# A change to a kernel

A Trainium2 kernel in raw Bass. Each change is traced through the code before it is run; then its result is given, and at the end why.

## The inputs

From the reference program:

~~~python
kernel_name = 'mk_conv_attn_hybrid_d2_conv_nchw512_r2_37b21f'
~~~

The reference program's inputs, by name, type and shape:

~~~text
x: float32 [16, 256, 32, 32]
L0_conv_Wq: float32 [32, 256]
L0_conv_bq: float32 [32]
L0_conv_Wk: float32 [32, 256]
L0_conv_bk: float32 [32]
L0_conv_Wv: float32 [32, 256]
L0_conv_bv: float32 [32]
L0_conv_Wo: float32 [256, 32]
L0_conv_bo: float32 [256]
L0_conv_gamma: float32 [1]
L1_attn_K1_w: float32 [256, 256]
L1_attn_K1_b: float32 [256]
L1_attn_Q1_w: float32 [256, 256]
L1_attn_K2_w: float32 [256, 256]
L1_attn_K2_b: float32 [256]
L1_attn_Q2_w: float32 [256, 256]
L1_attn_V_w: float32 [256, 256]
L1_attn_lambda_q1: float32 [8, 1]
L1_attn_lambda_k1: float32 [8, 1]
L1_attn_lambda_q2: float32 [8, 1]
L1_attn_lambda_k2: float32 [8, 1]
L1_attn_gn_w: float32 [256]
L1_attn_gn_b: float32 [256]
L1_attn_out_w: float32 [256, 256]
L1_attn_out_b: float32 [256]
L1_ffn_router: float32 [256, 8]
L1_ffn_shared_gate: float32 [256, 128]
L1_ffn_shared_up: float32 [256, 128]
L1_ffn_shared_down: float32 [128, 256]
L1_ffn_W_gate: float32 [8, 256, 128]
L1_ffn_W_up: float32 [8, 256, 128]
L1_ffn_W_down: float32 [8, 128, 256]
~~~

## The kernel

This version passes the check below. Parts that the changes do not touch are left out, as marked.

~~~python
from contextlib import ExitStack
import numpy as np
import concourse.bass as bass
from concourse import mybir
F32 = mybir.dt.float32
F32R = mybir.dt.float32r
ACT = mybir.ActivationFunctionType
ALU = mybir.AluOpType
AX = mybir.AxisListType
P = 128
B, C, N = 16, 256, 1024
CT = C // P
NT = N // P
HALF = 512
NH = N // HALF
CR = 32
NR = N // P
HEADS, HD = 8, 32
UNITS = 2 * HEADS
SCALE = float(HD) ** -0.5
E, HID = 8, 128
NE = E + 1
CQ = 256
AUX = 96
KS = AUX + 2
NST, NP, NS = 3, 4, 2
PAIRS = NT // 2
GROUPS = 3
def sum_groups(u):
    return ((0, 1, 2), (3, 4, 5), (6, 7)) if u < UNITS - 1 else ((0, 1, 2), (3, 4, 5))
def alone(u):
    return () if u < UNITS - 1 else (6, 7)
ADDED = [u * NT + kt for u in range(UNITS) for group in sum_groups(u) for kt in group[1:]]
LN_EPS = 1e-5
W_QK = 0
W_V = W_QK + 4 * CT * C
W_O = W_V + CT * C
W_R = W_O + CT * C
W_GU = W_R + CT * E
W_DOWN = W_GU + NE * 2 * CT * HID
W_SEL = W_DOWN + NE * C
W_SPLIT = W_SEL + E
F_QKV = 0
F_WO = F_QKV + CT * 3 * CR
F_ID = F_WO + C
F_BLK = F_ID + P
F_IDX = F_BLK + P
F_VEC = F_IDX + NT * E
(V_BVK, V_BO, V_GAM, V_K1B, V_K2B, V_GNW, V_GNB, V_OUTB, V_LAM, V_BQ) = (
    0, 1, 3, 4, 6, 8, 10, 12, 14, 46)
F_ALL = F_VEC + V_BQ + CR
def adds(tile):
    u, kt = divmod(tile, NT)
    upto = max([kt] + [group[1] for group in sum_groups(u) if kt == group[0]])
    return sum(at <= u * NT + upto for at in ADDED)
def ones_after(u, pair):
    late = {2: ((u, 0),), 0: ((u - 1, 1),), 1: ((u - 1, 2),)}.get(pair, ())
    return [(v, g) for v, g in late if v >= 0]
AHEAD = NT + 4
PROJ_BESIDE = ((5, 1), (5, 2), (5, 3), (6, 0), (6, 1), (6, 2), (6, 3), (7, 0))
TURN_AT = (2 * NT - AHEAD) // 2 - 1
BACK_BANK = (0, 1, 4, 5)
SPARE = (4, 7)
def ring_order():
    before = [("proj", 0), ("proj", 1), ("proj", 2), ("score", 0, 0)]
# ... lines 66 to 78 left out
VALUES_BEHIND = {("score", 0, q): (q,) for q in range(6)}
VALUES_BEHIND["turn", 0] = (6, 7)
VALUE_BANK = (6, 7, 4, 5)
BEFORE, BESIDE = ring_order()
RING = BEFORE + [item for place in sorted(BESIDE) for item in BESIDE[place]]
RING_AT = {item: n for n, item in enumerate(RING)}
TAIL = UNITS * NT - AHEAD
LAST_EVEN = (len(RING) - 1) // 2 * 2
def exp_bank(k):
    return 2 if k >= TAIL and k % 2 else 4
SLOT_USES = [len(range(s, UNITS, NST)) for s in range(NST)]
STACK_DMAS, AUX_DMAS = 5, 2
PROJ_STEPS = 16
DVE_STEPS = 128
RECIP_AT, HEAD_AT = (4, 5), 7
RECIPS = len(RECIP_AT)
FIRST_STEPS = 10
NORM_AT = (UNITS - 1, 0)
TOKENS_AT, RESIDUAL_AT = 7, 15
def build(nc, x, w_split, w_full, out):
    ctx = ExitStack()
    with ctx:
        def sb(name, shape, dt=F32):
            return ctx.enter_context(nc.sbuf_tensor(name, shape, dt))
        def sem(name):
            return ctx.enter_context(nc.semaphore(name))
# ... lines 105 to 111 left out
        res = sb("residual", [P, CT, N])
# ... lines 113 to 148 left out
        ps = ctx.enter_context(nc.psum_tensor("psum", [P, 8, HALF], F32))
        def wide(slot):
            return ps[:, 2 - 2 * slot:4 - 2 * slot, :]
        def ident():
            return wf[:, F_ID:F_ID + P]
        def vec(c, n=1, rows=P):
            return wf[0:rows, F_VEC + c:F_VEC + c + n]
        def conv_small(c):
            return small[0:CR, 32 + c:33 + c]
# ... lines 158 to 162 left out
        step = sem("dve_step")
        q_full, q_ready, vk_full, vk_ready = sem("conv_q_filled"), sem("conv_q_ready"), sem("conv_vk_filled"), sem("conv_vk_ready")
        kt_in, a_full, a_max, a_exp = sem("conv_keys_in"), sem("conv_scores_filled"), sem("conv_max"), sem("conv_exp")
        a_rec, a_ready, a2_full, a2_ready = sem("conv_recip"), sem("conv_probs_ready"), sem("conv_wo_filled"), sem("conv_wo_ready")
        c_full = sem("conv_filled")
        t_full, t_var, t_sd, t_rs = sem("tokens_filled"), sem("ln_var"), sem("ln_sd"), sem("ln_rstd")
        n_act, n_dve = sem("ln_normed_act"), sem("ln_normed_dve")
        back_full, back_hi, back_lo = sem("back_filled"), sem("back_hi"), sem("back_lo")
        v_full, v_ready = sem("v_filled"), sem("v_ready")
        ring_full, ring_free = sem("ring_filled"), sem("ring_free")
        proj_hi, k2_full, k2_low = sem("proj_hi"), sem("k2_filled"), sem("k2_low")
        stack_in = [sem(f"stack_in{s}") for s in range(NST)]
        aux_in = [sem(f"aux_in{s}") for s in range(NST)]
        st_full, p_ready, pv_done = sem("st_filled"), sem("probs_ready"), sem("pv_done")
        sum_pool, ones_done = sem("sum_by_pool"), sem("ones_done")
        o_free, oh_ready = sem("o_free"), sem("o_head_ready")
        o_in = [sem(f"o_in{s}") for s in range(2)]
        g_stat, g_full, g_var, g_sd, g_coef = sem("gn_stat"), sem("gn_filled"), sem("gn_var"), sem("gn_sd"), sem("gn_coefficients")
        on_ready, on_hi, on_lo = sem("on_ready"), sem("on_hi"), sem("on_lo")
        y1_full, y1_ready = sem("y1_filled"), sem("y1_ready")
        r_full, r_rows, r_z, r_exp, r_comb = sem("router_filled"), sem("router_rows"), sem("router_z"), sem("router_exp"), sem("combine_ready")
        cb_full, cb_row, cb_out = sem("combine_filled"), sem("combine_rows"), sem("combine_out")
        comb_rows = nc.dram_tensor("combine_rows_dram", (E, N), F32).ap()
        cb_in = [sem(f"combine_in{e}") for e in range(1, NE)]
        l_copied, l_stat, l_norm = sem("ln1_copied"), sem("ln1_stats"), sem("ln1_normed")
        res_in = sem("residual_in")
        f_read = sem("ffn_read")
        f_full, f_th, f_hid, f_hi, f_lo, f_down, f_out = (
            sem("ffn_filled"), sem("ffn_tanh"), sem("ffn_hidden"), sem("ffn_hidden_hi"), sem("ffn_hidden_lo"), sem("ffn_down"), sem("ffn_out"))
        block = ctx.enter_context(nc.Block())
        @block.sync
        def _(sp):
            sp.dma_start(wf[:, :], w_full).then_inc(full_in, 16)
            sp.dma_start(bqvk[0:CR], w_full[0:1, F_VEC + V_BQ:F_VEC + V_BQ + CR].rearrange("o c -> c o"), allow_slow_non_contiguous=True).then_inc(full_in, 16)
            sp.dma_start(bqvk[CR:3 * CR], w_full[0:2 * CR, F_VEC + V_BVK:F_VEC + V_BVK + 1],
                         allow_slow_non_contiguous=True).then_inc(full_in, 16)
            sp.dma_start(flat[:, 0:W_DOWN], w_split[:, 0:W_DOWN]).then_inc(raw_in, 16)
            sp.dma_start(raw_rest, w_split[:, W_DOWN:W_SPLIT]).then_inc(raw_in, 16)
            sp.dma_start(xin[:, :, :], x[0].rearrange("(t p) n -> p t n", p=P)).then_inc(x_in, 16)
            def load_keys(n):
                sp.wait_ge(vk_ready, n * NH + NH)
                sp.dma_start(kt_sb.rearrange("p r c -> p (r c)"), qvk_sb[2 * CR:3 * CR, :]
                             .rearrange("p (a n) -> p a n", a=4)).then_inc(kt_in, 16)
            load_keys(0)
            def batch(b, following):
# ... lines 208 to 236 left out
                def load_aux(u):
                    sp.wait_ge(ring_free, b * len(RING) + RING_AT["turn", u] + 1)
                    for part in range(2):
                        sp.dma_start(stack[AUX + part:AUX + part + 1, u % NST, 0, :].bitcast(F32)
                                     .rearrange("p (t n) -> p t n", t=NT),
                                     mrow[:, part, :].bitcast(F32)).then_inc(aux_in[u % NST], 16)
                def save_head(h):
                    sp.wait_ge(oh_ready, b * HEADS + h + 1)
                    for c in range(4 if h < HEADS - 1 else 2):
                        sp.dma_start(ocm[HD * (h % 4):HD * (h % 4) + HD, h // 4, c * CQ:(c + 1) * CQ],
                                     oh[HD * c:HD * c + HD, h % 2, :]).then_inc(o_in[h % 2], 16)
# ... lines 248 to 271 left out
                for half in range(NH):
                    sp.wait_ge(f_out, b * NH * CT + CT + CT * (half + 1))
                    cols = slice(half * HALF, (half + 1) * HALF)
                    sp.dma_start(out[b].rearrange("(t p) n -> p t n", p=P)[:, :, cols],
                                 last_out if half else res[:, :, cols]).then_inc(y_out[half], 16)
            with sp.Fori(0, B - 1) as b:
                batch(b, b + 1)
# ... lines 279 to 282 left out
        def _(pool):
# ... lines 284 to 286 left out
            with pool.Fori(0, B) as b:
                def add_head(h):
                    pool.wait_ge(o_free, b * UNITS + 2 * h + 2)
                    nc.gpsimd.tensor_tensor(oh[:, h % 2, :], oh[:, h % 2, :], ot[:, :],
                                            ALU.add).then_inc(oh_ready, 1)
                for u in range(UNITS):
                    for g, group in enumerate(sum_groups(u)):
                        n = u * GROUPS + g
                        total = psums[:, n % NS, :]
                        for kt in group[1:]:
# ... lines 297 to 302 left out
                            first = probs[:, (k - 1) % NP, :] if kt == group[1] else total
                            nc.gpsimd.tensor_tensor(total, first, probs[:, k % NP, :], ALU.add).then_inc(sum_pool, 1)
                        if g == 0 and u % 2 and u >= 3:
                            add_head((u - 3) // 2)
        @block.scalar
        def _(act):
# ... lines 309 to 314 left out
            def conv_vk(n, half):
                act.wait_ge(vk_full, n * NH + half + 1)
                nc.scalar.activation(qvk_sb[:, half * HALF:(half + 1) * HALF], ps[0:3 * CR, 2 + half, :],
                                     ACT.Identity, bias=bqvk).then_inc(vk_ready, 1)
            def conv_exp(n):
                act.wait_ge(a_max, n + 1)
                nc.scalar.activation(at_sb[:, 0, :], ps[0:CR, SPARE[0], C:C + CR], ACT.Exp, bias=conv_small(0),
                                     accum_out=conv_small(1)).then_inc(a_exp, 1)
# ... lines 323 to 326 left out
            def normalise(n):
                act.wait_ge(t_var, n * 2 + 2)
                nc.scalar.activation(small[:, 64:72], small[:, 56:64], ACT.Sqrt).then_inc(t_sd, 1)
                act.wait_ge(t_rs, n * 2 + 2)
                for k in (0, 2):
                    for tt in (2 * k, 2 * k + 1):
                        last = nc.scalar.activation(
                            xt[:, tt, :], ps[:, 4 + (k + 2) % 4, (tt % 2) * C:(tt % 2 + 1) * C], ACT.Identity,
                            bias=small[:, 80 + tt:81 + tt], scale=small[:, 72 + tt:73 + tt])
                    last.then_inc(n_act, 1)
            def copy_tokens(n, half):
                for k in range(2):
                    act.wait_ge(l_stat, n * 4 + 2 * half + k + 1)
                    nc.scalar.activation(xt[:, 4 * half + 2 * k:4 * half + 2 * k + 2, :],
                                         ps[:, SPARE[k], :].rearrange("p (t c) -> p t c", t=2),
                                         ACT.Copy).then_inc(l_copied, 1)
            def token_deviation(n):
                act.wait_ge(t_var, n * 2 + 1)
                nc.scalar.activation(small[:, 64:72], small[:, 56:64], ACT.Sqrt).then_inc(t_sd, 1)
            def normalise_tokens(n, half):
                act.wait_ge(t_rs, n * 2 + 1)
                act.wait_ge(l_copied, n * 4 + 4)
                for tt in range(4 * half, 4 * half + 4):
                    last = nc.scalar.activation(xt[:, tt, :], xt[:, tt, :], ACT.Identity,
                                                bias=small[:, 80 + tt:81 + tt], scale=small[:, 72 + tt:73 + tt])
                last.then_inc(l_norm, 1)
            def take_high(n, half):
                for k in range(2):
                    act.wait_ge(back_full, n * 8 + 2 * half + k + 1)
                    nc.scalar.activation(xh[:, k, half * HALF:(half + 1) * HALF], ps[:, SPARE[k], :],
                                         ACT.Copy).then_inc(back_hi, 1)
            def keep_residual(n, t):
                act.wait_ge(x_used, n * 4 + 4)
                nc.scalar.activation(res[:, t, :], xin[:, t, :], ACT.Copy).then_inc(res_in, 1)
            for t in range(CT):
                keep_residual(0, t)
# ... lines 363 to 369 left out
            with act.Fori(0, B) as b:
                def layer_norm():
                    for k in range(4):
                        act.wait_ge(back_full, b * 8 + 4 + k + 1)
                        cols = slice((k // 2) * HALF, (k // 2 + 1) * HALF)
                        nc.scalar.activation(xh[:, k % 2, cols], ps[:, BACK_BANK[k], :], ACT.Copy).then_inc(back_hi, 1)
                def take_projection(t, half, g, src):
                    dst = stage[:, 0, t, half * HALF:(half + 1) * HALF].bitcast(F32R)
                    if t % 2 == 0:
                        ins = nc.scalar.activation(dst, src, ACT.Copy, scale=SCALE)
                    else:
                        ins = nc.scalar.activation(dst, src, ACT.Identity, bias=vec((V_K1B, V_K2B)[t // 2] + g))
                    ins.then_inc(proj_hi, 1)
                def project(t):
                    act.wait_ge(ring_full, b * len(RING) + RING_AT["proj", t] + 1)
                    for half in range(NH):
                        take_projection(t, half, 0, wide(RING_AT["proj", t] % 2)[:, half, :])
                def project_part(t, half, g):
                    act.wait_ge(ring_full, b * len(RING) + RING_AT["part", t, half, g] + 1)
                    take_projection(t, half, g, wide(RING_AT["part", t, half, g] % 2)[:, 0, :])
                def copy_values(k):
                    act.wait_ge(v_full, b * 4 + k + 1)
                    nc.scalar.activation(vt[:, 2 * k:2 * k + 2, :],
                                         ps[:, VALUE_BANK[k], :].rearrange("p (t c) -> p t c", t=2),
                                         ACT.Copy).then_inc(v_ready, 1)
# ... lines 395 to 420 left out
                def norm_coefficients(t):
                    act.wait_ge(g_var, b * CT + t + 1)
                    nc.scalar.activation(small[:, 104 + t:105 + t], small[:, 102 + t:103 + t], ACT.Sqrt,
                                         bias=small[:, 111:112]).then_inc(g_sd, 1)
                    act.wait_ge(g_coef, b * CT + t + 1)
                def norm_heads(t, half, dst):
                    return nc.scalar.activation(dst[:, t, half * HALF:(half + 1) * HALF], ocm[:, t, half * HALF:(half + 1) * HALF],
                                                ACT.Identity, scale=small[:, 106 + t:107 + t], bias=small[:, 108 + t:109 + t])
                norm_coefficients(0)
                for s in range(2):
                    act.wait_ge(o_in[s], (b * (HEADS // 2) + HEADS // 4) * 4 * 16)
                for half in range(NH):
                    norm_heads(0, half, on_sb)
                    norm_heads(0, half, xh).then_inc(on_hi, 1)
                act.wait_ge(oh_ready, (b + 1) * HEADS)
                for c in (2, 3):
                    h = HEADS - 1
                    nc.scalar.dma_start(ocm[HD * (h % 4):HD * (h % 4) + HD, h // 4, c * CQ:(c + 1) * CQ],
                                        oh[HD * c:HD * c + HD, h % 2, :]).then_inc(o_in[h % 2], 16)
                norm_coefficients(1)
                for s in range(2):
                    act.wait_ge(o_in[s], (b + 1) * (HEADS // 2) * 4 * 16)
                for half in range(NH):
                    norm_heads(1, half, xh).then_inc(on_hi, 1)
                normalise(b)
                layer_norm()
                for half in range(NH):
                    conv_vk(b + 1, half)
                act.wait_ge(r_z, b + 1)
                nc.scalar.activation(route[:, 1, :], route[:, 0, :], ACT.Exp).then_inc(r_exp, 1)
                def hidden_hi(i):
                    act.wait_ge(f_hid, b * NH * NE + i + 1)
                    if i >= 2:
                        act.wait_ge(f_down, b * NH * NE + i - 1)
                    nc.scalar.activation(hh[:, i % 2, :], hid[:, i % 2, :], ACT.Copy).then_inc(f_hi, 1)
                for i in range(NH * NE):
                    half, e = divmod(i, NE)
                    last_one = i == NH * NE - 1
                    if last_one:
                        hidden_hi(i - 1)
                    act.wait_ge(f_full, b * NH * NE + i + 1)
                    if i >= 2:
                        act.wait_ge(f_hid, b * NH * NE + i - 1)
                    nc.scalar.activation(th[:, i % 2, :], ps[:, 2 + 3 * (i % 2), :], ACT.Tanh,
                                         scale=0.5).then_inc(f_th, 1)
                    if i == 1:
                        act.wait_ge(cb_full, b + 1)
                        nc.scalar.activation(comb_t, ps[0:E, 0:2, :].rearrange("p h n -> p (h n)"),
                                             ACT.Copy).then_inc(cb_row, 1)
                    if i and not last_one:
                        hidden_hi(i - 1)
                    if i == 3:
                        conv_exp(b + 1)
                    if i == 3:
                        nc.scalar.activation(last_out, res[:, :, HALF:N], ACT.Copy).then_inc(res_saved, 1)
                    if i in (RESIDUAL_AT, RESIDUAL_AT + 1):
                        if i == RESIDUAL_AT:
# ... lines 478 to 491 left out
        def _(dve):
# ... lines 493 to 495 left out
            for m in range(2):
                v.tensor_tensor(small[:, 8 * m:8 * m + 8], lam[:, m, 0, :], lam[:, m, 1, :],
                                ALU.mult).then_inc(setup_step, 1)
            v.tensor_scalar(gbo[:, :], vec(V_BO, 2), vec(V_GAM), None, ALU.mult).then_inc(setup, 1)
            dve.wait_ge(setup_step, 3)
            v.tensor_tensor(small[:, 40:48], small[:, 24:32], small[:, 16:24], ALU.subtract).then_inc(setup_step, 1)
            dve.wait_ge(setup_step, 4)
            v.tensor_scalar(nlam[:, :], small[:, 40:48], -0.2, None, ALU.add).then_inc(setup, 1)
            dve.wait_ge(setup, 4)
            v.tensor_tensor(wl[:, 0:W_DOWN], flat[:, 0:W_DOWN], wh[:, 0:W_DOWN], ALU.subtract).then_inc(setup, 1)
# ... lines 506 to 511 left out
            def conv_q(n):
                dve.wait_ge(q_full, n + 1)
                v.tensor_copy(qt_sb, ps[:, SPARE[0], 0:NR * CR].rearrange("p (r c) -> p r c", r=NR)).then_inc(q_ready, 1)
            def conv_max(n):
                dve.wait_ge(a_full, n + 1)
                v.tensor_reduce(conv_small(0), ps[0:CR, SPARE[0], C:C + CR], AX.X, ALU.max, negate=True).then_inc(a_max, 1)
            def conv_probs(n):
                dve.wait_ge(a_exp, n + 1)
                v.reciprocal(conv_small(2), conv_small(1)).then_inc(a_rec, 1)
                dve.wait_ge(a_rec, n + 1)
                v.tensor_scalar(at_sb[:, 1:5, :], at_sb[:, 0:1, :].broadcast_to([CR, 4, CR]), conv_small(2),
                                None, ALU.mult).then_inc(a_ready, 1)
            def conv_wo(n):
                dve.wait_ge(a2_full, n + 1)
                v.tensor_scalar(a2_sb, ps[CR:2 * CR, SPARE[1], 0:C], wf[CR:2 * CR, F_VEC + V_GAM:F_VEC + V_GAM + 1], None, ALU.mult).then_inc(a2_ready, 1)
            def residual(n, half):
                cols = slice(half * HALF, (half + 1) * HALF)
                for t in range(CT):
                    k = CT * half + t
                    dve.wait_ge(c_full, n * 4 + 1 + k)
                    v.scalar_tensor_tensor(xin[:, t, cols], ps[:, SPARE[t], :], gbo[:, t:t + 1], xin[:, t, cols],
                                           ALU.add, ALU.add).then_inc(x_used, 1)
            conv_q(0)
            conv_max(0)
# ... lines 536 to 540 left out
            def link_from(base, ins):
                taken[0] += 1
                ins.then_inc(step, 1)
                dve.wait_ge(step, base + taken[0])
            def token_statistics(n, half):
                for k in range(2):
                    dve.wait_ge(t_full, n * 8 + 2 * half + k + 1)
                    for q in range(2):
                        tt = 4 * half + 2 * k + q
                        ins = v.bn_stats(small[:, 112 + 6 * tt:118 + 6 * tt], ps[:, SPARE[k], q * C:(q + 1) * C])
                        if q == 0:
                            ins.then_inc(step, 1)
                            taken[0] += 1
                    ins.then_inc(l_stat, 1)
            def statistics(n, base):
                for k in range(4):
                    dve.wait_ge(t_full, n * 8 + 4 + k + 1)
                    for tt in (2 * k, 2 * k + 1):
                        v.bn_stats(small[:, 112 + 6 * (tt % 8):118 + 6 * (tt % 8)],
                                   ps[:, 4 + (k + 2) % 4, (tt % 2) * C:(tt % 2 + 1) * C]).then_inc(step, 1)
                        taken[0] += 1
                variance(base)
            def variance(base):
                dve.wait_ge(step, base + taken[0])
                even, odd = small[:, 113:160:6], small[:, 116:160:6]
                v.tensor_tensor(small[:, 88:96], even, odd, ALU.subtract).then_inc(step, 1)
                v.tensor_tensor(small[:, 48:56], small[:, 114:160:6], small[:, 117:160:6], ALU.add).then_inc(step, 1)
                taken[0] += 2
                link_from(base, v.tensor_tensor(small[:, 40:48], even, odd, ALU.add))
                v.scalar_tensor_tensor(small[:, 88:96], small[:, 88:96], 0.25, small[:, 88:96],
                                       ALU.mult, ALU.mult).then_inc(step, 1)
                taken[0] += 1
                link_from(base, v.tensor_scalar(small[:, 48:56], small[:, 48:56], 1.0 / C, LN_EPS, ALU.mult, ALU.add))
                v.tensor_tensor(small[:, 56:64], small[:, 48:56], small[:, 88:96], ALU.add).then_inc(t_var, 1)
            def deviation(n, i, base):
                dve.wait_ge(t_sd, n * 2 + i + 1)
                link_from(base, v.reciprocal(small[:, 72:80], small[:, 64:72]))
                v.scalar_tensor_tensor(small[:, 80:88], small[:, 40:48], -0.5, small[:, 72:80],
                                       ALU.mult, ALU.mult).then_inc(t_rs, 1)
            def normalise(n, base):
                deviation(n, 1, base)
                dve.wait_ge(t_rs, n * 2 + 2)
                for k in (1, 3):
                    for tt in (2 * k, 2 * k + 1):
                        last = v.tensor_scalar(xt[:, tt, :], ps[:, 4 + (k + 2) % 4, (tt % 2) * C:(tt % 2 + 1) * C],
                                               small[:, 72 + tt:73 + tt], small[:, 80 + tt:81 + tt],
                                               ALU.mult, ALU.add)
                    last.then_inc(n_dve, 1)
            def take_low(n, half):
                for k in range(2):
                    cols = slice(half * HALF, (half + 1) * HALF)
                    dve.wait_ge(back_hi, n * 8 + 2 * half + k + 1)
                    v.tensor_tensor(xl[:, k, cols], ps[:, SPARE[k], :], xh[:, k, cols], ALU.subtract).then_inc(back_lo, 1)
            for half in range(NH):
                token_statistics(0, half)
# ... lines 596 to 601 left out
            with dve.Fori(0, B) as b:
                taken[0] = 0
                base = b * DVE_STEPS + FIRST_STEPS
                def link(ins):
                    link_from(base, ins)
                def layer_norm():
                    for k in range(4):
                        cols = slice((k // 2) * HALF, (k // 2 + 1) * HALF)
                        dve.wait_ge(back_hi, b * 8 + 4 + k + 1)
                        v.tensor_tensor(xl[:, k % 2, cols], ps[:, BACK_BANK[k], :], xh[:, k % 2, cols],
                                        ALU.subtract).then_inc(back_lo, 1)
                def ring_step(item):
# ... lines 614 to 627 left out
                    elif item[0] == "score":
                        _, u, q = item
                        v.tensor_reduce(nm[:, u % 2, q:q + 1], flat_in, AX.X, ALU.max,
                                        negate=True).then_inc(ring_free, 1)
                    else:
                        u = item[1]
# ... lines 634 to 640 left out
                def sum_recips(u, part):
                    if part == 0:
                        dve.wait_ge(ones_done, b * UNITS * GROUPS + (u + 1) * GROUPS)
                        if u:
                            dve.wait_ge(o_free, b * UNITS + u)
                    cols = slice(part * CQ // RECIPS, (part + 1) * CQ // RECIPS)
                    taken[0] += 1
                    v.reciprocal(rec[:, cols], ps[:, 6 + u % 2, CQ + cols.start:CQ + cols.stop]).then_inc(step, 1)
                def head_out(u):
                    h, bank = u // 2, 6 + u % 2
                    dve.wait_ge(step, base + taken[0])
                    if u % 2 == 0:
                        if h >= 2:
                            dve.wait_ge(o_in[h % 2], (b * (HEADS // 2) + h // 2) * 4 * 16)
                        v.tensor_tensor(oh[:, h % 2, :], ps[:, bank, 0:CQ], rec[:, :], ALU.mult).then_inc(o_free, 1)
                    else:
                        if h:
                            dve.wait_ge(oh_ready, b * HEADS + h)
                        v.scalar_tensor_tensor(ot[:, :], ps[:, bank, 0:CQ], nlam[:, h:h + 1], rec[:, :],
                                               ALU.mult, ALU.mult).then_inc(o_free, 1)
                def head_statistics(h):
                    dve.wait_ge(oh_ready, b * HEADS + h + 1)
                    v.bn_stats(small[:, 112 + 6 * h:118 + 6 * h], oh[:, h % 2, :]).then_inc(step, 1)
                    taken[0] += 1
                def norm_sums(t):
                    dve.wait_ge(step, base + taken[0])
                    means = small[:, 113 + 24 * t:135 + 24 * t:3]
                    v.tensor_copy(small[:, 0:8], means).then_inc(step, 1)
                    taken[0] += 1
                    link(v.tensor_tensor(small[:, 40:48], means, means, ALU.mult))
                    link(v.scalar_tensor_tensor(small[:, 8:16], small[:, 114 + 24 * t:136 + 24 * t:3], 2.0 / CQ, small[:, 40:48],
                                                ALU.mult, ALU.add))
                    v.tensor_reduce(small[:, 88 + 4 * t:92 + 4 * t], small[:, 0:16].rearrange("p (a n) -> p a n", n=4), AX.X,
                                    ALU.add).then_inc(g_stat, 1)
                def norm_variance(t):
                    dve.wait_ge(g_full, b * CT + t + 1)
                    groups = ps[:, 4 * t, 0:4].rearrange("p (a s) -> p a s", s=2)
                    for side in range(2):
                        rows = slice(64 * side, 64 * side + 64)
                        v.tensor_copy(small[rows, 96 + 2 * t:98 + 2 * t], groups[rows, :, side]).then_inc(step, 1)
                        taken[0] += 1
                    dve.wait_ge(step, base + taken[0])
                    mean, square = small[:, 96 + 2 * t:97 + 2 * t], small[:, 97 + 2 * t:98 + 2 * t]
                    v.scalar_tensor_tensor(small[:, 102 + t:103 + t], mean, mean, square, ALU.mult, ALU.subtract,
                                           reverse1=True).then_inc(g_var, 1)
                def norm_rest(t):
                    scale, mean = small[:, 106 + t:107 + t], small[:, 96 + 2 * t:97 + 2 * t]
                    dve.wait_ge(g_sd, b * CT + t + 1)
                    link(v.reciprocal(scale, small[:, 104 + t:105 + t]))
                    link(v.tensor_tensor(scale, scale, vec(V_GNW + t), ALU.mult))
                    v.scalar_tensor_tensor(small[:, 108 + t:109 + t], mean, scale, vec(V_GNB + t), ALU.mult, ALU.subtract,
                                           reverse1=True).then_inc(g_coef, 1)
                    dve.wait_ge(g_coef, b * CT + t + 1)
                def norm_low(t, half):
                    cols = slice(half * HALF, (half + 1) * HALF)
                    dve.wait_ge(on_hi, b * NH * CT + NH * t + half + 1)
                    v.tensor_tensor(xl[:, t, cols], on_sb[:, t, cols], xh[:, t, cols],
                                    ALU.subtract).then_inc(on_lo, 1)
                def ahead_of_score(u, kt):
                    if u and kt == RECIP_AT[0]:
                        sum_recips(u - 1, 0)
                def beside_score(u, kt):
                    if u % 2 == 0 and u >= 4 and kt == 1:
                        head_statistics((u - 4) // 2)
                    if u and kt == RECIP_AT[1]:
                        sum_recips(u - 1, 1)
                    if u and kt == HEAD_AT:
                        head_out(u - 1)
                    if u == UNITS - 1 and kt == NT - 1:
                        head_statistics(HEADS - 2)
                def k2_low_part(half):
                    cols = slice(half * HALF, (half + 1) * HALF)
                    dve.wait_ge(proj_hi, b * PROJ_STEPS + 6 + half + 1)
                    v.scalar_tensor_tensor(stage[:, 1, 3, cols].bitcast(F32R), ps[:, 4 + half, :], vec(V_K2B),
                                           stage[:, 0, 3, cols], ALU.add, ALU.subtract).then_inc(k2_low, 1)
                for item in BEFORE:
                    ring_step(item)
# ... lines 718 to 740 left out
                head_out(UNITS - 1)
                dve.wait_ge(o_free, (b + 1) * UNITS)
                v.tensor_tensor(oh[:, (HEADS - 1) % 2, :], oh[:, (HEADS - 1) % 2, :], ot[:, :],
                                ALU.add).then_inc(oh_ready, 1)
                head_statistics(HEADS - 1)
                norm_sums(1)
                norm_low(0, 0)
                norm_variance(1)
                norm_rest(1)
                norm_low(0, 1)
                for s in range(2):
                    dve.wait_ge(o_in[s], (b + 1) * (HEADS // 2) * 4 * 16)
                for half in range(NH):
                    cols = slice(half * HALF, (half + 1) * HALF)
                    v.tensor_scalar(on_sb[:, 1, cols], ocm[:, 1, cols], small[:, 107:108],
                                    small[:, 109:110], ALU.mult, ALU.add).then_inc(on_ready, 1)
                    dve.wait_ge(on_ready, b * NH + half + 1)
                    norm_low(1, half)
                for k in range(4):
                    t, cols = k % 2, slice((k // 2) * HALF, (k // 2 + 1) * HALF)
                    if k == 0:
                        dve.wait_ge(res_in, b * CT + CT)
                    dve.wait_ge(y1_full, b * 4 + k + 1)
                    v.scalar_tensor_tensor(res[:, t, cols], ps[:, k, :], vec(V_OUTB + t), res[:, t, cols],
                                           ALU.add, ALU.add).then_inc(y1_ready, 1)
                statistics(b, base)
                normalise(b, base)
                layer_norm()
                def r3(i):
                    return route[:, i, :].rearrange("p (t e) -> p t e", t=NT)
                def wide8(col):
                    return small[:, col:col + NT].unsqueeze(2).broadcast_to([P, NT, E])
                dve.wait_ge(r_full, b * 2 + 1)
                v.tensor_copy(lrow, ps[:, 6:8, :].rearrange("p h n -> p (h n)")).then_inc(r_rows, 1)
                dve.wait_ge(r_full, b * 2 + 2)
                lg = ps[:, 7, 0:NT * E].rearrange("p (t e) -> p t e", t=NT)
                link(v.tensor_reduce(small[:, 0:8], lg, AX.X, ALU.max, negate=True))
                v.tensor_tensor(r3(0), lg, wide8(0), ALU.add).then_inc(r_z, 1)
                dve.wait_ge(r_exp, b + 1)
                link(v.tensor_reduce(small[:, 0:8], r3(1), AX.X, ALU.add))
                link(v.reciprocal(small[:, 8:16], small[:, 0:8]))
                link(v.tensor_tensor(r3(0), r3(1), wide8(8), ALU.mult))
                idx = wf[:, F_IDX:F_IDX + NT * E].rearrange("p (t e) -> p t e", t=NT)
# ... lines 784 to 795 left out
                def hidden_lo(i):
                    dve.wait_ge(f_hi, b * NH * NE + i + 1)
                    v.tensor_tensor(hl[:, i % 2, :], hid[:, i % 2, :], hh[:, i % 2, :], ALU.subtract).then_inc(f_lo, 1)
                def sum_out(half):
                    dve.wait_ge(f_down, b * NH * NE + (half + 1) * NE)
                    for t in range(CT):
                        cols = slice(half * HALF, (half + 1) * HALF)
                        onto = last_out[:, t, :] if half else res[:, t, cols]
                        v.tensor_tensor(onto, ps[:, t, :], onto, ALU.add).then_inc(f_out, 1)
                for i in range(NH * NE):
                    half, e = divmod(i, NE)
# ... lines 807 to 858 left out
        def _(pe):
            mm = nc.tensor.matmul
            def split_mm(dst, w, wn, act_cols, first=True, last=True):
                n, ins = 0, None
                for kt in range(CT):
                    for wt, xx in ((wh, xh), (wl, xh), (wh, xl)):
                        ins = mm(dst, wt[:, w + kt * wn[0]:w + kt * wn[0] + wn[1]], xx[:, kt, act_cols],
                                 start=(first and n == 0), stop=(last and n == 3 * CT - 1))
                        n += 1
                return ins
# ... lines 869 to 872 left out
            def conv_q(n):
                qr = qvk_sb[0:CR, :].rearrange("p (m r) -> p r m", r=NR)
                for r in range(NR):
                    last = nc.tensor.transpose(ps[:, SPARE[0], r * CR:(r + 1) * CR], qr[:, r, :],
                                               wf[0:CR, F_ID:F_ID + CR])
                last.then_inc(q_full, 1)
            def conv_vk(n, half):
                if half == 0:
                    pe.wait_ge(x_in, n * 16 + 16)
                for kt in range(CT):
                    last = mm(ps[0:3 * CR, 2 + half, :], wqvk[:, kt, :],
                              xin[:, kt, half * HALF:(half + 1) * HALF], start=(kt == 0), stop=(kt == CT - 1))
                last.then_inc(vk_full, 1)
            def conv_scores(n):
                pe.wait_ge(q_ready, n + 1)
                pe.wait_ge(kt_in, n * 16 + 16)
                for r in range(NR):
                    last = mm(ps[0:CR, SPARE[0], C:C + CR], qt_sb[:, r, :], kt_sb[:, r, :], start=(r == 0), stop=(r == NR - 1))
                last.then_inc(a_full, 1)
            def conv_wo(n):
                pe.wait_ge(a_ready, n + 1)
                mm(ps[:, SPARE[1], 0:C], at_sb[:, 1:5, :].rearrange("p a c -> p (a c)"), wf[0:CR, F_WO:F_WO + C],
                   start=True, stop=True).then_inc(a2_full, 1)
            def conv_last(n, half):
                for t in range(CT):
                    if half:
                        pe.wait_ge(x_used, n * 4 + t + 1)
                    elif t == 0:
                        pe.wait_ge(a2_ready, n + 1)
                    mm(ps[:, SPARE[t], :], a2_sb[:, t * P:(t + 1) * P],
                       qvk_sb[CR:2 * CR, half * HALF:(half + 1) * HALF], start=True, stop=True).then_inc(c_full, 1)
            def first_tokens(n, half):
                for k in range(2):
                    if half:
                        pe.wait_ge(l_copied, n * 4 + k + 1)
                    elif k == 0:
                        pe.wait_ge(x_used, n * 4 + 4)
                    for q in range(2):
                        tt = 4 * half + 2 * k + q
                        for ct in range(CT):
                            last = nc.tensor.transpose(ps[:, SPARE[k], q * C + ct * P:q * C + ct * P + P],
                                                       xin[:, ct, tt * P:(tt + 1) * P], ident())
                    last.then_inc(t_full, 1)
            def first_back(n, half):
                pe.wait_ge(l_norm, n * 2 + half + 1)
                for k in range(2):
                    if half:
                        pe.wait_ge(back_lo, n * 8 + k + 1)
                    for q in range(4):
                        tt = 4 * half + q
                        last = nc.tensor.transpose(ps[:, SPARE[k], q * P:(q + 1) * P], xt[:, tt, k * P:(k + 1) * P], ident())
                    last.then_inc(back_full, 1)
            def first_projection(n, half):
                pe.wait_ge(back_lo, n * 8 + 2 * half + 2)
                return split_mm(wide(0)[:, half, :], W_QK, (C, P), slice(half * HALF, (half + 1) * HALF))
            for half in range(NH):
                conv_vk(0, half)
            pe.wait_ge(vk_ready, NH)
            conv_q(0)
            conv_scores(0)
            conv_wo(0)
            for half in range(NH):
                conv_last(0, half)
            for half in range(NH):
                first_tokens(0, half)
            for half in range(NH):
                first_back(0, half)
            first_projection(0, 0)
            def tokens(n):
                for tt in range(NT):
                    if tt % 4 == 0:
                        pe.wait_ge(y1_ready, n * 4 + tt // 2 + 2)
                    for ct in range(CT):
                        last = nc.tensor.transpose(ps[:, 4 + (tt // 2 + 2) % 4, (tt % 2) * C + ct * P:(tt % 2) * C + ct * P + P],
                                                   res[:, ct, tt * P:(tt + 1) * P], ident())
                    if tt % 2:
                        last.then_inc(t_full, 1)
            def norm_groups(b, t):
                pe.wait_ge(g_stat, b * CT + t + 1)
                mm(ps[:, 4 * t, 0:4], wf[:, F_BLK:F_BLK + P], small[:, 88 + 4 * t:92 + 4 * t],
                   start=True, stop=True).then_inc(g_full, 1)
            def attention(b):
                def ring_step(item):
                    n = RING_AT[item]
                    if n >= 2:
                        pe.wait_ge(ring_free, b * len(RING) + n - 1)
                    slot = wide(n % 2)
                    if item[0] == "proj":
                        t = item[1]
                        if item[1] == 0:
# ... lines 963 to 965 left out
                        for half in range(NH) if item[1] else ():
                            last = split_mm(slot[:, half, :], W_QK + t * CT * C, (C, P),
                                            slice(half * HALF, (half + 1) * HALF))
                    elif item[0] == "part":
                        _, t, half, g = item
# ... lines 971 to 999 left out
                def ones_mm(u, tile, last):
                    for c in range(4):
                        ins = mm(ps[HD * c:HD * c + HD, 6 + u % 2, CQ:2 * CQ], ones[:, :],
                                 tile[:, c * CQ:(c + 1) * CQ], start=False, stop=last, skip_group_check=True)
                    return ins
                def add_up(u, g):
                    pe.wait_ge(sum_pool, b * len(ADDED) + adds(u * NT + sum_groups(u)[g][-1]))
                    ones_mm(u, psums[:, (u * GROUPS + g) % NS, :], g == len(sum_groups(u)) - 1).then_inc(ones_done, 1)
                def values(tt):
                    if tt in (4, 6):
                        pe.wait_ge(k2_low, b * NH + tt // 2 - 1)
                    n = 0
                    for kt in range(CT):
                        for xx, wt in ((xh, wh), (xh, wl), (xl, wh)):
                            last = mm(ps[:, VALUE_BANK[tt // 2], (tt % 2) * C:(tt % 2 + 1) * C], xx[:, kt, tt * P:(tt + 1) * P],
                                      wt[:, W_V + kt * C:W_V + (kt + 1) * C], start=(n == 0), stop=(n == 5))
                            n += 1
                    if tt % 2:
                        last.then_inc(v_full, 1)
                for item in BEFORE:
                    ring_step(item)
                    if item == ("proj", 2):
                        for half in range(NH):
                            split_mm(ps[:, 4 + half, :], W_QK + 3 * CT * C, (C, P),
                                     slice(half * HALF, (half + 1) * HALF)).then_inc(k2_full, 1)
                    for tt in VALUES_BEHIND.get(item, ()):
                        values(tt)
                pe.wait_ge(v_ready, b * 4 + 4)
                for u in range(UNITS):
                    s = u % NST
                    pe.wait_ge(aux_in[s], (b * SLOT_USES[s] + u // NST + 1) * AUX_DMAS * 16)
                    for pair in range(PAIRS):
                        for kt in (2 * pair, 2 * pair + 1):
                            k = u * NT + kt
                            for half in range(NH):
# ... lines 1035 to 1038 left out
                                elif k >= 1:
                                    pe.wait_ge(p_ready, b * 2 * UNITS * NT + 2 * k + half - 1)
                                mm(ps[:, exp_bank(k) + half, :], stack[0:KS, s, 1, kt * P:(kt + 1) * P],
                                   stack[0:KS, s, 0, half * HALF:(half + 1) * HALF], start=True,
                                   stop=True).then_inc(st_full, 1)
                            for item in BESIDE[u, pair][slice(0, 2) if kt % 2 == 0 else slice(2, None)]:
                                if item[0] != "turn":
                                    ring_step(item)
                        if (u, pair) == (NORM_AT[0], NORM_AT[1] + 1):
                            norm_groups(b, 0)
                        if k >= 2:
                            weighted(*divmod(k - 2, NT))
                        weighted(*divmod(k - 1, NT))
                        for late in ones_after(u, pair):
                            add_up(*late)
                        for item in BESIDE[u, pair]:
                            if item[0] == "turn":
                                ring_step(item)
                weighted(UNITS - 1, NT - 1)
                add_up(UNITS - 1, 1)
            def behind_attention(b):
                def layer_norm():
                    tokens(b)
                    for half in range(NH):
                        pe.wait_ge(y1_ready, b * 4 + 4)
                        conv_vk(b + 1, half)
                    for k in range(4):
                        if k % 2 == 0:
                            pe.wait_ge(n_act, b * 2 + k // 2 + 1)
                            pe.wait_ge(n_dve, b * 2 + k // 2 + 1)
                        for q in range(4):
                            tt = 4 * (k // 2) + q
                            last = nc.tensor.transpose(ps[:, BACK_BANK[k], q * P:(q + 1) * P],
                                                       xt[:, tt, (k % 2) * P:(k % 2 + 1) * P], ident())
                        last.then_inc(back_full, 1)
                def project_out(kt, half, low):
                    pe.wait_ge(on_lo if low else on_hi, b * NH * CT + NH * kt + half + 1)
                    cols = slice(half * HALF, (half + 1) * HALF)
                    for k in (2 * half, 2 * half + 1):
                        w = W_O + kt * C + (k % 2) * P
                        for n, (wt, xx) in enumerate(((wh, xl),) if low else ((wh, xh), (wl, xh))):
                            last = mm(ps[:, k, :], wt[:, w:w + P], xx[:, kt, cols],
                                      start=(kt == 0 and not low and n == 0), stop=(kt == CT - 1 and low))
                        if kt == CT - 1 and low:
                            last.then_inc(y1_full, 1)
                for half in range(NH):
                    project_out(0, half, False)
                norm_groups(b, 1)
                for half in range(NH):
                    project_out(0, half, True)
                for half in range(NH):
                    project_out(1, half, False)
                    project_out(1, half, True)
                layer_norm()
                for half in range(NH):
                    pe.wait_ge(back_lo, b * 8 + 4 + 2 * half + 2)
                    last = split_mm(ps[:, 6 + half, :], W_R, (E, P), slice(half * HALF, (half + 1) * HALF))
                last.then_inc(r_full, 1)
                def turn_logits():
                    pe.wait_ge(r_rows, b + 1)
                    nc.tensor.transpose(ps[:, 7, 0:P], lrow[:, 0:P], ident())
                    for tt in range(1, NT):
                        last = nc.tensor.transpose(ps[:, 7, tt * E:(tt + 1) * E], lrow[0:E, tt * P:(tt + 1) * P],
                                                   wf[0:E, F_ID:F_ID + E])
                    last.then_inc(r_full, 1)
                def down(i):
                    half, e = divmod(i, NE)
                    if i == 0:
                        pe.wait_ge(cb_row, b + 1)
                    pe.wait_ge(f_lo, b * NH * NE + i + 1)
                    if e == 0 and half:
                        pe.wait_ge(f_out, b * NH * CT + 2 * CT)
                    for t in range(CT):
# ... lines 1112 to 1162 left out
def kernel(**inputs):
# ... lines 1164 to 1166 left out
    def by_rows(w):
        return w.reshape(CT, P, -1).transpose(1, 0, 2).reshape(P, -1)
    def spread(vec):
        return np.broadcast_to(vec.reshape(1, -1), (P, vec.size))
    def column(vec):
        return vec.reshape(-1, P).T
    def pad(w):
        return np.concatenate([w, np.zeros((P - w.shape[0], w.shape[1]), np.float32)])
# ... lines 1175 to 1188 left out
    idx = np.tile(E - np.arange(E, dtype=np.float32), (P, NT))
# ... lines 1190 to 1199 left out
    args = [nc.dram_tensor(k, w.shape, mybir.dt.from_np(w.dtype), kind="ExternalInput").ap()
            for k, w in arrays.items()]
    out = nc.dram_tensor("y_dram", (B, C, N), F32, kind="ExternalOutput").ap()
# ... lines 1203 to 1206 left out
~~~

## The check

Each version is built for the chip and then run in the instruction-level simulator with its race detector on. The run must end, and the outputs must be finite and agree with the reference within bounds. A version can fail by a data race, a semaphore race, a deadlock, NaN or inf, wrong values, a read of memory that it has not written, or a refusal by the build. The simulator fills memory that was never written with NaN and refuses most reads of bytes that still belong to an earlier tile.

## Change 1, to the kernel above

~~~diff
--- before.py
+++ after.py
@@ -179,7 +179,7 @@
         o_in = [sem(f"o_in{s}") for s in range(2)]
         g_stat, g_full, g_var, g_sd, g_coef = sem("gn_stat"), sem("gn_filled"), sem("gn_var"), sem("gn_sd"), sem("gn_coefficients")
         on_ready, on_hi, on_lo = sem("on_ready"), sem("on_hi"), sem("on_lo")
-        y1_full, y1_ready = sem("y1_filled"), sem("y1_ready")
+        y1_full, y1_act, y1_dve = sem("y1_filled"), sem("y1_by_act"), sem("y1_by_dve")
         r_full, r_rows, r_z, r_exp, r_comb = sem("router_filled"), sem("router_rows"), sem("router_z"), sem("router_exp"), sem("combine_ready")
         cb_full, cb_row, cb_out = sem("combine_filled"), sem("combine_rows"), sem("combine_out")
         comb_rows = nc.dram_tensor("combine_rows_dram", (E, N), F32).ap()
@@ -442,6 +442,10 @@
                     act.wait_ge(o_in[s], (b + 1) * (HEADS // 2) * 4 * 16)
                 for half in range(NH):
                     norm_heads(1, half, xh).then_inc(on_hi, 1)
+                for half in range(NH):
+                    act.wait_ge(y1_full, b * 4 + 2 * half + 1)
+                    nc.scalar.activation(res[:, 0, half * HALF:(half + 1) * HALF], ps[:, 2 * half, :], ACT.Identity,
+                                         bias=vec(V_OUTB)).then_inc(y1_act, 1)
                 normalise(b)
                 layer_norm()
                 for half in range(NH):
@@ -756,13 +760,10 @@
                                     small[:, 109:110], ALU.mult, ALU.add).then_inc(on_ready, 1)
                     dve.wait_ge(on_ready, b * NH + half + 1)
                     norm_low(1, half)
-                for k in range(4):
-                    t, cols = k % 2, slice((k // 2) * HALF, (k // 2 + 1) * HALF)
-                    if k == 0:
-                        dve.wait_ge(res_in, b * CT + CT)
-                    dve.wait_ge(y1_full, b * 4 + k + 1)
-                    v.scalar_tensor_tensor(res[:, t, cols], ps[:, k, :], vec(V_OUTB + t), res[:, t, cols],
-                                           ALU.add, ALU.add).then_inc(y1_ready, 1)
+                for half in range(NH):
+                    cols = slice(half * HALF, (half + 1) * HALF)
+                    dve.wait_ge(y1_full, b * 4 + 2 * half + 2)
+                    v.tensor_scalar(res[:, 1, cols], ps[:, 2 * half + 1, :], vec(V_OUTB + 1), None, ALU.add).then_inc(y1_dve, 1)
                 statistics(b, base)
                 normalise(b, base)
                 layer_norm()
@@ -941,7 +942,8 @@
             def tokens(n):
                 for tt in range(NT):
                     if tt % 4 == 0:
-                        pe.wait_ge(y1_ready, n * 4 + tt // 2 + 2)
+                        pe.wait_ge(y1_act, n * 2 + tt // 4 + 1)
+                        pe.wait_ge(y1_dve, n * 2 + tt // 4 + 1)
                     for ct in range(CT):
                         last = nc.tensor.transpose(ps[:, 4 + (tt // 2 + 2) % 4, (tt % 2) * C + ct * P:(tt % 2) * C + ct * P + P],
                                                    res[:, ct, tt * P:(tt + 1) * P], ident())
@@ -1060,7 +1062,8 @@
                 def layer_norm():
                     tokens(b)
                     for half in range(NH):
-                        pe.wait_ge(y1_ready, b * 4 + 4)
+                        pe.wait_ge(y1_act, b * 2 + 2)
+                        pe.wait_ge(y1_dve, b * 2 + 2)
                         conv_vk(b + 1, half)
                     for k in range(4):
                         if k % 2 == 0:
@@ -1078,12 +1081,15 @@
                         w = W_O + kt * C + (k % 2) * P
                         for n, (wt, xx) in enumerate(((wh, xl),) if low else ((wh, xh), (wl, xh))):
                             last = mm(ps[:, k, :], wt[:, w:w + P], xx[:, kt, cols],
-                                      start=(kt == 0 and not low and n == 0), stop=(kt == CT - 1 and low))
+                                      start=False, stop=(kt == CT - 1 and low))
                         if kt == CT - 1 and low:
                             last.then_inc(y1_full, 1)
-                for half in range(NH):
-                    project_out(0, half, False)
+                pe.wait_ge(res_in, b * CT + CT)
+                for k in range(4):
+                    mm(ps[:, k, :], ident(), res[:, k % 2, k // 2 * HALF:(k // 2 + 1) * HALF], start=True, stop=False)
+                project_out(0, 0, False)
                 norm_groups(b, 1)
+                project_out(0, 1, False)
                 for half in range(NH):
                     project_out(0, half, True)
                 for half in range(NH):
~~~

### Trace

1. The diff, hunk by hunk.
 - Semaphores: `y1_ready` becomes `y1_act` and `y1_dve`.
 - ScalarE: two new activations read banks 0 and 2 and write `res[:, 0, ...]`, waiting on `y1_full`.
 - VectorE: four residual adds and the `res_in` wait become two `tensor_scalar` on banks 1 and 3 into `res[:, 1, ...]`.
 - `tokens`: waits on both new semaphores.
 - `behind_attention.layer_norm`: the same two waits before `conv_vk`.
 - `project_out`: `start=False` throughout. Four identity matmuls with `start=True` go first into banks 0 to 3, behind `res_in`. `norm_groups(b, 1)` moves between `project_out(0, 0, False)` and `project_out(0, 1, False)`.

2. Semaphore counts.
 - `y1_full` rises in the order k = 0, 1, 2, 3. For b = 0 ScalarE waits for 1 and 3, VectorE for 2 and 4, which match banks 0, 2 and 1, 3.
 - In `tokens`, tt = 0 waits for both at 2n+1 and tt = 4 for 2n+2. For n = 15 these are 31 and 32, the final counts.
 - Each new semaphore has one incrementing engine, so the counts close.

3. Is `res` read before its overwrite? The identity matmuls read it on TensorE ahead of every projection. The Trainium skill's TensorE page states that matmuls start and complete in program order, so `last.then_inc(y1_full, 1)` follows those reads. The removed VectorE `res_in` wait is carried through TensorE's own wait and `y1_full`. This closes.

4. Does the accumulation hold? `mm(ps[:, k, :], ident(), res[...], start=True, stop=False)` covers all 512 columns and 128 partitions of bank k. The next projections add to it. The interposed `norm_groups(b, 1)` starts a group in bank 4, a different zero region. Value: x plus projection, then bias; this equals the old sum up to rounding. Bank k receives t = k % 2 and half = k // 2, as `project_out` and the readers assume. This closes.

5. Operands. ScalarE `Identity` with a [P, 1] bias, reading PSUM and writing SBUF, is legal. VectorE `tensor_scalar` has one PSUM tensor and a pointer scalar. The identity comes from `wf`, loaded at the start and already used for transposes. No illegal operand appears.

6. Does the moved `norm_groups(b, 1)` form a cycle?
 - TensorE now waits for `on_hi` at 4b+1 before it.
 - ScalarE gives that after `norm_coefficients(0)` and the `o_in` waits for heads in the first half, none of which needs `norm_groups(b, 1)`.
 - VectorE's `norm_low(0, 0)` needs the same `on_hi`; its `norm_variance(1)` then needs `g_full`, which TensorE gives after `project_out(0, 0, False)`.
 - No cycle.

7. Who used banks 0 to 3 last? Before the change the first write to bank 0 behind attention was `project_out(0, 0, False)`, after `pe.wait_ge(on_lo if low else on_hi, ...)`. Now the first write waits only `pe.wait_ge(res_in, b * CT + CT)`. For b = 0 the two `keep_residual(0, t)` calls before ScalarE's loop bring `res_in` to 2, so it is met long before attention ends. What did the `on_hi` wait protect?

8. Banks 2 and 3: `exp_bank(127)` is 2, read by ScalarE's last exponentials. The final `weighted(UNITS - 1, NT - 1)` consumes those probabilities; its waits are left out, so the exact ordering line is not printed. Banks 0 and 1 as ring slot 1: the tail reuses the other slot from tile 117, and `load_aux` chains `ring_free` through `aux_in` to TensorE. No failure is claimed from either.

9. Bank 0 has one more reader. `norm_groups(b, 0)` runs at unit 15, pair 1, and writes `ps[:, 4 * t, 0:4]`, which for t = 0 is bank 0, columns 0 to 3, raising `g_full`. VectorE's `norm_variance(0)` waits for `g_full`, then does two `tensor_copy` from `groups = ps[:, 4 * t, 0:4]`, all partitions over the two sides. Its call is in the left-out VectorE lines, but by that wait it must follow TensorE's `norm_groups(b, 0)`, and ScalarE's wait `g_var` 1 needs it.

10. What orders that read ahead of the new write? Formerly: copies, then `g_var`, `g_sd`, `g_coef`, ScalarE's `norm_coefficients(0)`, `norm_heads`, `on_hi`, TensorE. The identity matmul for k = 0 is now issued before any `on_hi` wait, so this chain no longer stands in front of it.

11. Could another wait on TensorE supply the order? The candidates after `norm_groups(b, 0)`:
 - `p_ready`: raised by ScalarE's exponentials, ahead of its printed `norm_coefficients(0)`.
 - `sum_pool`: raised by GpSimd. In unit 15 its printed VectorE dependence is `add_head(6)` with `o_free` at 14, from `head_out(13)`, which runs in unit 14, before this `g_full` exists.
 - `ring_free`: the ring ends ahead of tile 116 while unit 15 begins at tile 120.
 - `o_free` from `head_out(14)` and `head_out(15)`: no printed TensorE wait takes it before the identity matmuls.
 - `res_in`: ScalarE, from the prologue or the previous batch.
 `weighted` is partly left out; its job for unit 15 needs bank 7 freed by `head_out(13)`, which is again too early.

12. Consequence: a TensorE write of the whole of bank 0 and a VectorE read of bank 0 on the same quadrants are unordered. The Trainium skill's PSUM page says two engines on one bank and quadrant collide and must be guarded by semaphore. Several tiles pass between them, so the values may be right on a usual schedule, but no printed semaphore orders the pair. It recurs in every batch.

13. Is `norm_variance(1)` exposed likewise? It reads bank 4; the later writer is `tokens` after `y1_dve`, which VectorE raises after that read. This closes.

14. Forecast: counts, values, operands and liveness hold. The finding is the early `start=True` write of bank 0 against `norm_variance(0)`'s copies, orphaned by placing the matmuls ahead of `on_hi`. A data race is expected; the remaining doubt is an ordering wait in the unprinted lines.

Verdict before the run: it fails with a data race (chance of passing: 16 in 100).

### Result

The version failed with a data race.

~~~text
PsumBankConflict: PSUM bank conflict (core 0): PE WRITE(psum) and the earlier DVE READ(psum) both use PSUM bank 0, partitions 0-31, and nothing orders them: the earlier instruction is DVE instruction #272 and engine PE is only synchronized with DVE instructions through #267.
Prior Instruction I-4467 : DVE TensorCopy wait:S[gn_filled]>=R[DVE_tmp_4464] out=[dt.float32@small_set+96:[[160, 64], [1, 2]]] in=[dt.float32@psum_set:[[4096, 64], [2, 2]]]  update:S[dve_step]++1
Current Instruction I-7202 :  PE Matmult wait:S[residual_in]>=R[PE_tmp_7199] out=[dt.float32@psum_set:[[4096, 128], [1, 512]]] in=[dt.float32@residual_set:[[2048, 128], [1, 512]], dt.float32@w_full_set+448:[[846, 128], [1, 128]]] start_tensor_calc=True stop_tensor_calc=False tile_size=(128, 128) tile_position=(0, 0) 
~~~

## Trying a fix

Steps 9 to 12 found it: I-7202 is the k = 0 identity matmul writing bank 0, and I-4467 is a `norm_variance(0)` copy, DVE #272; PE is synchronized only through #267. A wait on `g_var` orders both copies first without holding the matmuls for `on_hi`.

~~~diff
--- before.py
+++ after.py
@@ -1085,4 +1085,5 @@
                         if kt == CT - 1 and low:
                             last.then_inc(y1_full, 1)
+                pe.wait_ge(g_var, b * CT + 1)
                 pe.wait_ge(res_in, b * CT + CT)
                 for k in range(4):
~~~

VectorE raises `g_var` to 2b+1 only after its `step` wait has covered both copies, so the pair is ordered. The next increment needs `norm_groups(b, 1)`, issued behind this wait, so the count cannot race, and ScalarE already needs the same value before `on_hi`. The remaining risk is banks 2 and 3, which lose the `on_hi` order against the last exponentials; the left-out waits of `weighted` likely cover them. Chance of passing: 88 in 100.

The patched version passed the check.

The run confirms that the `g_var` wait orders the bank 0 pair, and the forecast's likely cover for banks 2 and 3, a guess at left-out lines of `weighted`, met no complaint; the patched version was not run on a chip. The patch cures the fault. It gives up only the start of the identity matmuls ahead of `norm_variance(0)`; they still need no `on_hi`. Under this check no other printed place needs mending.

## Why change 1 failed

The rule is the Trainium skill's, from its PSUM page: two engines on one bank and quadrant need a semaphore between them. Before the change, the `on_hi` wait in `project_out(0, 0, False)` stood ahead of the first write to bank 0 behind attention; `res_in` says nothing of VectorE's copies.

A chip does not arbitrate; if the two overlapped it would raise `PSUM_COLLISION` and could return wrong data. Whether they would overlap in time is not run.

The trace in hindsight. The forecast was right. Steps 9 to 12 decided it and hold. Step 8 rested on left-out lines of `weighted` and closed nothing; the patched version passes with only the `g_var` wait added, so under this check banks 1 to 3 needed no further wait. Step 11 also rested partly on the unprinted `weighted`; the message settles it, since no other wait had brought TensorE's view of VectorE as far as the copy. Step 9 inferred the place of the unprinted call from its `g_full` wait, and the message bears out that wait.

To carry over. When matmuls are put ahead of an existing wait on TensorE, list every other engine that last read or wrote each bank they write, including small side results such as group sums, and check that a wait still orders those accesses before the new write.
